# Re-timing of the start-up phase (value-weight PSUM banks, PE and ACT order, Pool pacing) and of the last iteration's transposes

A Trainium2 kernel in raw Bass, reviewed for correctness before it was run.

## The reference

~~~python
import numpy as np
import jax
import jax.numpy as jnp
def _softmax(x, axis=-1):
    return jax.nn.softmax(x, axis=axis)
def _gelu(x):
    return jax.nn.gelu(x, approximate=True)
def _silu(x):
    return jax.nn.silu(x)
def _sigmoid(x):
    return jax.nn.sigmoid(x)
def _layernorm(x, axis=-1, eps=1e-05):
    m = jnp.mean(x, axis=axis, keepdims=True)
    v = jnp.var(x, axis=axis, keepdims=True)
    return (x - m) / jnp.sqrt(v + eps)
def _scatter_add(tgt, idx, src, axis=0):
    return tgt.at[idx].add(src)
def _segment_sum(src, seg, n):
    return jax.ops.segment_sum(src, seg, n)
kernel_name = 'mk_flamingo_gated_d1_seqx_r4_d47246'
def setup_inputs(seed: int=0):
    np.random.seed(seed)
    _w = jnp.asarray
    def _rec_inputs():
        import jax
        import jax.numpy as jnp
        _rk = jax.random.key(seed)
        x = -9.806e-05 + 1 * jax.random.normal(jax.random.fold_in(_rk, 1), (4, 1024, 256), jnp.float32)
        _lenS = 1024 - jax.random.randint(jax.random.fold_in(_rk, 7), (4,), 0, max(1, 1024 // 4) + 1, jnp.int32)
        _lenS2 = 64 - jax.random.randint(jax.random.fold_in(_rk, 8), (4,), 0, max(1, 64 // 4) + 1, jnp.int32)
        _ctx_1024P = jax.random.normal(jax.random.fold_in(_rk, 11), (4, 16, 256), jnp.float32)
        _ctx_1024c = jax.random.dirichlet(jax.random.fold_in(_rk, 511), 0.3 * jnp.ones((16,), jnp.float32), (4, 64))
        _ctx_1024t = jnp.einsum('bsk,bkd->bsd', _ctx_1024c, _ctx_1024P)
        _ctx_1024t = _ctx_1024t * jax.lax.rsqrt(jnp.mean(jnp.square(_ctx_1024t)) + 1e-12) * 0.953939
        ctx_1024 = -1.52775e-05 + 0.999936 * (_ctx_1024t + 0.3 * jax.random.normal(jax.random.fold_in(_rk, 611), (4, 64, 256), jnp.float32))
        _g = jax.random.normal(jax.random.fold_in(_rk, 9001), (2, 1), jnp.float32)
        _g = jnp.sign(_g) * jnp.maximum(jnp.abs(_g), 1.0) + (_g == 0) * 1.0
        g_xattn = _g[0]
        g_ffn = _g[1]
        return (x, ctx_1024, g_xattn, g_ffn)
    x, ctx_1024, g_xattn, g_ffn = _rec_inputs()
    def _L0_xattn_setup():
        import jax, jax.numpy as jnp
        import numpy as np
        D = 256
        NUM_ITERS = 3
        EPS = 1e-06
        SCALE = D ** (-0.5)
        def rmsnorm(x, w, eps=EPS):
            return x * jax.lax.rsqrt(jnp.mean(x * x, axis=-1, keepdims=True) + eps) * w
        def gru_cell(x, h, wih, whh, bih, bhh):
            gx = x @ wih.T + bih
            gh = h @ whh.T + bhh
            xr, xz, xn = jnp.split(gx, 3, axis=-1)
            hr, hz, hn = jnp.split(gh, 3, axis=-1)
            r = jax.nn.sigmoid(xr + hr)
            z = jax.nn.sigmoid(xz + hz)
            n = jnp.tanh(xn + r * hn)
            return (1.0 - z) * n + z * h
        key = jax.random.key(seed)
        ks = jax.random.split(key, 8)
        B, K, M, d = (8, 64, 1024, D)
        w_std = d ** (-0.5)
        return {'slots': jax.random.normal(ks[0], (B, K, d), jnp.float32), 'P': jax.random.normal(ks[1], (B, M, d), jnp.float32), 'Wq': jax.random.normal(ks[2], (d, d), jnp.float32) * w_std, 'Wk': jax.random.normal(ks[3], (d, d), jnp.float32) * w_std, 'Wv': jax.random.normal(ks[4], (d, d), jnp.float32) * w_std, 'gru_wih': jax.random.normal(ks[5], (3 * d, d), jnp.float32) * w_std, 'gru_whh': jax.random.normal(ks[6], (3 * d, d), jnp.float32) * w_std, 'gru_bih': jnp.zeros((3 * d,), jnp.float32), 'gru_bhh': jnp.zeros((3 * d,), jnp.float32), 'slot_norm_w': jnp.ones((d,), jnp.float32), 'input_norm_w': jnp.ones((d,), jnp.float32)}
    _L0_xattn_all = _L0_xattn_setup()
    _L0_xattn_in = {k: v for k, v in _L0_xattn_all.items() if k in ('Wq', 'Wk', 'Wv', 'gru_wih', 'gru_whh', 'gru_bih', 'gru_bhh', 'slot_norm_w', 'input_norm_w')}
    del _L0_xattn_all
    def _L0_ffn_setup():
        import jax, jax.numpy as jnp
        import numpy as np
        import math
        E = 16
        TOP_K = 2
        D = 256
        F = 1024
        SH = 512
        key = jax.random.key(seed)
        ks = jax.random.split(key, 10)
        s = lambda k, shape, fan: jax.random.normal(k, shape, jnp.float32) / np.sqrt(fan)
        return {'x': jax.random.normal(ks[0], (32, 64, D), jnp.float32), 'gate_w': s(ks[1], (E, D), D), 'up_w': s(ks[2], (E, F, D), D), 'up_b': s(ks[3], (E, F), D), 'gw': s(ks[4], (E, F, D), D), 'gb': s(ks[5], (E, F), D), 'down_w': s(ks[6], (E, D, F), F), 'down_b': s(ks[7], (E, D), F), 'sh_gate_w': s(ks[8], (SH, D), D), 'sh_up_w': s(ks[9], (SH, D), D), 'sh_down_w': s(jax.random.fold_in(key, 11), (D, SH), SH)}
    _L0_ffn_all = _L0_ffn_setup()
    _L0_ffn_in = {k: v for k, v in _L0_ffn_all.items() if k in ('gate_w', 'up_w', 'up_b', 'gw', 'gb', 'down_w', 'down_b', 'sh_gate_w', 'sh_up_w', 'sh_down_w')}
    del _L0_ffn_all
    return {'x': x, 'ctx_1024': ctx_1024, 'g_xattn': g_xattn, 'g_ffn': g_ffn, 'L0_xattn_Wq': _L0_xattn_in['Wq'], 'L0_xattn_Wk': _L0_xattn_in['Wk'], 'L0_xattn_Wv': _L0_xattn_in['Wv'], 'L0_xattn_gru_wih': _L0_xattn_in['gru_wih'], 'L0_xattn_gru_whh': _L0_xattn_in['gru_whh'], 'L0_xattn_gru_bih': _L0_xattn_in['gru_bih'], 'L0_xattn_gru_bhh': _L0_xattn_in['gru_bhh'], 'L0_xattn_slot_norm_w': _L0_xattn_in['slot_norm_w'], 'L0_xattn_input_norm_w': _L0_xattn_in['input_norm_w'], 'L0_ffn_gate_w': _L0_ffn_in['gate_w'], 'L0_ffn_up_w': _L0_ffn_in['up_w'], 'L0_ffn_up_b': _L0_ffn_in['up_b'], 'L0_ffn_gw': _L0_ffn_in['gw'], 'L0_ffn_gb': _L0_ffn_in['gb'], 'L0_ffn_down_w': _L0_ffn_in['down_w'], 'L0_ffn_down_b': _L0_ffn_in['down_b'], 'L0_ffn_sh_gate_w': _L0_ffn_in['sh_gate_w'], 'L0_ffn_sh_up_w': _L0_ffn_in['sh_up_w'], 'L0_ffn_sh_down_w': _L0_ffn_in['sh_down_w']}
def reference(x, ctx_1024, g_xattn, g_ffn, L0_xattn_Wq, L0_xattn_Wk, L0_xattn_Wv, L0_xattn_gru_wih, L0_xattn_gru_whh, L0_xattn_gru_bih, L0_xattn_gru_bhh, L0_xattn_slot_norm_w, L0_xattn_input_norm_w, L0_ffn_gate_w, L0_ffn_up_w, L0_ffn_up_b, L0_ffn_gw, L0_ffn_gb, L0_ffn_down_w, L0_ffn_down_b, L0_ffn_sh_gate_w, L0_ffn_sh_up_w, L0_ffn_sh_down_w):
    import jax
    import jax.numpy as jnp
    def _L0_xattn_ref(slots, P, Wq, Wk, Wv, gru_wih, gru_whh, gru_bih, gru_bhh, slot_norm_w, input_norm_w):
        import jax, jax.numpy as jnp
        import numpy as np
        D = 256
        NUM_ITERS = 3
        EPS = 1e-06
        SCALE = D ** (-0.5)
        def rmsnorm(x, w, eps=EPS):
            return x * jax.lax.rsqrt(jnp.mean(x * x, axis=-1, keepdims=True) + eps) * w
        def gru_cell(x, h, wih, whh, bih, bhh):
            gx = x @ wih.T + bih
            gh = h @ whh.T + bhh
            xr, xz, xn = jnp.split(gx, 3, axis=-1)
            hr, hz, hn = jnp.split(gh, 3, axis=-1)
            r = jax.nn.sigmoid(xr + hr)
            z = jax.nn.sigmoid(xz + hz)
            n = jnp.tanh(xn + r * hn)
            return (1.0 - z) * n + z * h
        Pn = rmsnorm(P, input_norm_w)
        k_proj = Pn @ Wk.T
        v_proj = Pn @ Wv.T
        for _ in range(NUM_ITERS):
            sn = rmsnorm(slots, slot_norm_w)
            q_proj = sn @ Wq.T
            scores = jnp.einsum('bkd,bmd->bkm', q_proj, k_proj) * SCALE
            attn = jax.nn.softmax(scores, axis=-2)
            attn = attn / (jnp.sum(attn, axis=-1, keepdims=True) + EPS)
            updates = jnp.einsum('bkm,bmd->bkd', attn, v_proj)
            slots = gru_cell(updates, slots, gru_wih, gru_whh, gru_bih, gru_bhh)
        return slots
    def _L0_ffn_ref(x, gate_w, up_w, up_b, gw, gb, down_w, down_b, sh_gate_w, sh_up_w, sh_down_w):
        import jax, jax.numpy as jnp
        import numpy as np
        import math
        E = 16
        TOP_K = 2
        D = 256
        F = 1024
        SH = 512
        B, S, Dm = x.shape
        h = x.reshape(-1, Dm)
        T = h.shape[0]
        scores = jax.nn.sigmoid(h @ gate_w.T)
        cap = math.ceil(T / E * TOP_K)
        topk_score, topk_ids = jax.lax.top_k(scores.T, cap)
        xin = h[topk_ids]
        up = jnp.einsum('ecd,efd->ecf', xin, up_w) + up_b[:, None, :]
        g = jnp.einsum('ecd,efd->ecf', xin, gw) + gb[:, None, :]
        eo = jax.nn.silu(g) * up
        eo = jnp.einsum('ecf,edf->ecd', eo, down_w) + down_b[:, None, :]
        flat = (eo * topk_score[..., None]).reshape(-1, Dm)
        out = jnp.zeros_like(h).at[topk_ids.reshape(-1)].add(flat)
        out = out.reshape(B, S, Dm)
        shared = jax.nn.silu(jnp.einsum('bsd,fd->bsf', x, sh_gate_w)) * jnp.einsum('bsd,fd->bsf', x, sh_up_w)
        shared = jnp.einsum('bsf,df->bsd', shared, sh_down_w)
        return out + shared
    x = x + jnp.tanh(g_xattn[0]) * _L0_xattn_ref(_layernorm(x, axis=-1), ctx_1024, L0_xattn_Wq, L0_xattn_Wk, L0_xattn_Wv, L0_xattn_gru_wih, L0_xattn_gru_whh, L0_xattn_gru_bih, L0_xattn_gru_bhh, L0_xattn_slot_norm_w, L0_xattn_input_norm_w)
    x = x + jnp.tanh(g_ffn[0]) * _L0_ffn_ref(_layernorm(x, axis=-1), L0_ffn_gate_w, L0_ffn_up_w, L0_ffn_up_b, L0_ffn_gw, L0_ffn_gb, L0_ffn_down_w, L0_ffn_down_b, L0_ffn_sh_gate_w, L0_ffn_sh_up_w, L0_ffn_sh_down_w)
    return x
_drawn_inputs = setup_inputs
def setup_inputs(seed=0):
    import zlib
    import numpy as np
    out = dict(_drawn_inputs(seed))
    spreads = {'L0_xattn_gru_bih': (0.0, 0.1),
     'L0_xattn_gru_bhh': (0.0, 0.1),
     'L0_xattn_slot_norm_w': (1.0, 0.2),
     'L0_xattn_input_norm_w': (1.0, 0.2)}
    factors = {}
    for name, (base, spread) in spreads.items():
        noise = np.random.default_rng([zlib.crc32(name.encode()), seed]).standard_normal(out[name].shape)
        drawn = base * np.exp(spread * noise) if base else spread * noise
        out[name] = jnp.asarray(drawn.astype(out[name].dtype))
    for name, factor in factors.items():
        out[name] = (out[name] * factor).astype(out[name].dtype)
    return out
~~~

## The kernel before

This version passed the check below.

Parts that the change does not touch are left out, as marked.

~~~python
import concourse.bass as bass
from concourse import mybir
from contextlib import ExitStack
F32 = mybir.dt.float32
F32R = mybir.dt.float32r
F16 = mybir.dt.float16
I32 = mybir.dt.int32
U32 = mybir.dt.uint32
ALU = mybir.AluOpType
ACT = mybir.ActivationFunctionType
AX = mybir.AxisListType.X
P = 128
GROUP = 512
BLK = GROUP // P
RSQRT_MAGIC = 0x5F3759DF
class Steps:
    def __init__(self, eng, sem, done=0):
        self.eng, self.sem, self.n = eng, sem, done
    def add(self, ins):
        ins.then_inc(self.sem, 1)
        self.n += 1
    def wait(self):
# ... lines 23 to 33 left out
def flamingo_kernel(nc, x, ctx_tok, tanh_in, wq, wk_t, wv_t, wih_t, whh_t, vectors, gate_t,
                    w_expert, gate_b, up_b, down_b, w_shared, out):
    T, D = x.shape
    M = ctx_tok.shape[0]
    B = 4
    MB = M // B
    KC = D // P
    G = T // GROUP
    PAIRS = B // 2
    GPP = G // PAIRS
    ITERS = 3
    SCALE = float(D) ** -0.5
    RMS_EPS, LN_EPS, ATTN_EPS = 1e-6, 1e-5, 1e-6
    assert KC == 2 and MB == 64 and T // B == 2 * GROUP and GPP == 4
    NB = GPP * BLK
    LOW = 32
    NR = LOW + NB
    NT = GPP * BLK
    E = gate_t.shape[1]
    CAP = -(-T // E) * 2
    WCOL = 6 * P
    FS = w_shared.shape[1]
    FE = w_expert.shape[2]
    HALF_F = FE // 2
    LAG = 2
    BITS = 30
    EDGE = (BITS - LAG) // 2
    G_BIS = EDGE // BLK
    ROW = D + E
    BIG = 8192.0
    HALF_T = T // 2
    AW, BW = 32, 16
    NW = BLK * G
    HALVES = 2
    HW = NW // HALVES
    HC = HW * E
    RING = 4
    AHEAD = 5
    assert G * E == P and CAP == AW * BW and E % BLK == 0 and FS == BLK == 4
    with ExitStack() as whole:
        def ps(name, shape, dt=F32):
            return whole.enter_context(nc.psum_tensor(name, shape, dt))
        def sem(name):
            return whole.enter_context(nc.semaphore(name))
        START = 16512
# ... lines 79 to 95 left out
        O = 544
        END = O + 212288
# ... lines 98 to 232 left out
        HALF_S = T * 4
# ... lines 234 to 240 left out
        b_down = Region(O + 181248, O + 197632)("b_down", [P, E, D])
        side = ps("side", [P, 2, 512])
        ssq = side[:, 0, :]
        s_hi = sem("s_hi")
        s_lo = sem("s_lo")
# ... lines 246 to 248 left out
        def rows_of(b):
            return slice(b * MB, (b + 1) * MB)
        def sum_squares(pe, run, pair, g4, wait_read=None):
            pe.wait_ge(s_sq, run + 1)
            if wait_read is not None:
                pe.wait_ge(*wait_read)
# ... lines 255 to 266 left out
        W = 3 * D // 2
        FIRST = (0, 2, 1, 3)
        NORM_BY_VECTOR = (0, 2, 4, 5)
        NORM_BY_SCALAR = (1, 3, 6, 7)
        C_IDENT, C_KQ, C_MASK, C_PARTS = 3, 4, 14, 11
        C_OWN = C_MASK + 2 * GPP
        C_PICK = C_OWN + 4
# ... lines 274 to 282 left out
        m_w = sem("m_w")
        e_w = sem("e_w")
        a_whi = sem("a_whi")
        a_own = sem("a_own")
# ... lines 287 to 293 left out
        wide = ps("wide", [P, 4, 512])
        down = ps("down", [P, 2, 512])
        with ExitStack() as main:
            gate_banks = wide
            gate_r, gate_z, gate_h, gate_x = (gate_banks[:, i, :] for i in range(4))
            score = down
            rms_b = side[:, 1, :]
            csum_t = rms_b[:, P:P + NB]
            small = side[:, 0, :]
            logit = side[:, 1, :]
            egate, eup, edown, exps = wide[:, 0:2, :], wide[:, 2:4, :], down, side
            m_r, m_z, m_h, m_x = (sem(f"m_{n}") for n in "rzhx")
            a_r, a_z, a_h, a_n = (sem(f"a_{n}") for n in "rzhn")
            v_q = sem("v_q")
            v_pre, v_mix, v_new = (sem(f"v_{n}") for n in ("pre", "mix", "new"))
            v_ms = sem("v_ms")
            v_rms = sem("v_rms")
            v_rmsd = sem("v_rmsd")
            m_rmst = sem("m_rmst")
            v_diag = sem("v_diag")
            m_score, m_rms, m_csum = sem("m_score"), sem("m_rms"), sem("m_csum")
            a_rms = sem("a_rms")
            v_recd, m_rect, v_dia2, m_rec = (sem(n) for n in ("v_recd", "m_rect", "v_dia2", "m_rec"))
            v_mul, v_top, v_neg, a_exp, v_rden, v_rsum = (sem(n) for n in
                                                          ("v_mul", "v_top", "v_neg", "a_exp", "v_rden", "v_rsum"))
            v_rec, v_attn, a_attn, v_alo = sem("v_rec"), sem("v_attn"), sem("a_attn"), sem("v_alo")
            d_attn = [sem(f"d_attn{h}") for h in range(2)]
            d_first = sem("d_first")
            DMA_ATTN = 2 * 2 * 16
            v_sh1 = sem("v_sh1")
            n_x1 = sem("n_x1")
            a_pick = sem("a_pick")
            v_bias = sem("v_bias")
            POOL_LOW = ()
            small_banks = (side[:, 1, :], down[:, 0, :], down[:, 1, :], side[:, 0, :])
            vw_bank = (1, 2, 3, 0)
            def turn_banks(g):
                if g >= G1:
                    return down[:, :, :]
                first = FIRST.index(g) % 2 * KC
                return wide[:, first:first + KC, :]
            def normed(g):
                if g in NORM_BY_VECTOR:
                    return n_x, NORM_BY_VECTOR.index(g) + 1
                return n_x1, NORM_BY_SCALAR.index(g) + 1
            def norm_of(g):
                return (mv0, rstd0, shift0) if g < G1 else (mv1, rstd1, shift1)
            UNITS = 2 * G
            def tokens(pair, g4):
                g = pair * GPP + g4
                return slice(g * GROUP, (g + 1) * GROUP)
            LAST = ITERS - 1
            RUN_UNITS = ITERS * UNITS
            TURN = LAST * UNITS + 2 * GPP
            rows = nc.dram_tensor("token_rows", (T, ROW), F32, kind="Internal").ap()
            ids = nc.dram_tensor("token_ids", (E, CAP), U32, kind="Internal").ap()
            idv = ids.rearrange("(q f) (a b) -> a f q b", f=BLK, b=BW)
            hrows = rows[:, 0:D].rearrange("(g b p) d -> g p b d", b=BLK, p=P)
            orows = out.rearrange("(g b p) d -> g p b d", b=BLK, p=P)
            l_w = [sem("l_w0"), sem("l_w1")]
            l_idx, p_idx, g_in_, w_y = sem("l_idx"), sem("p_idx"), sem("gathered"), sem("w_y")
            hg = work[:, 0:4, :].rearrange("p a t -> p (a t)").rearrange("p (s b d) -> p s b d", b=BLK, d=D)
            x_ring = work[:, 4:8, :].rearrange("p a t -> p (a t)").rearrange("p (s b d) -> p s b d", b=BLK, d=D)
            above = work[:, 0, :]
            tie = work[:, 1, :]
            count = work[:, 2, :]
            taken = work[:, 3, :]
            slot = work[:, 4, :]
            ones = work[:, 5, :]
            slot_i = work[:, 6, :].bitcast(I32)
# ... lines 364 to 369 left out
            QS = E // BLK
            def digits(part, n):
                return part.bitcast(F16).rearrange("p (w q n e) -> p (w q) n e", q=QS, n=n, e=BLK)
            HOT_A, HOT_B = HC * AW // 2, HC * BW // 2
            HOT_K = HOT_A // KC
# ... lines 375 to 380 left out
            X_AGAIN = 32 + 32
# ... lines 382 to 384 left out
            v2 = sem("v2")
            v_x1, v_st, v_ln, a_norm, v_norm = (
                sem(n) for n in ("v_x1", "v_st", "v_ln", "a_norm", "v_norm"))
            a_hh, m_sub, a_hlo, v_hlo = sem("a_hh"), sem("m_sub"), sem("a_hlo"), sem("v_hlo")
            p_gw, p_sh, a_sh, p_neg, p_bit = (sem(n) for n in ("p_gw", "p_sh", "a_sh", "p_neg", "p_bit"))
# ... lines 390 to 411 left out
            def slot_banks(g):
                return (down, down, side, side, down, down, down, wide[:, 2:4, :])[g]
            def h_banks(g):
                return (side, side, side, side, side, down, wide[:, 0:2, :], down)[g]
            def h_low_done(g):
                return (a_hlo, g + 1) if g < G - 1 else (v_hlo, 1)
            CHAINS = ((0, 1, 2), (3, 4), (5,), (6,), (7,))
            CHAIN_OF = (0, 0, 0, 1, 1, 2, 3, 4)
# ... lines 420 to 429 left out
            def _(sp):
# ... lines 431 to 468 left out
                def load_x(g):
# ... lines 470 to 473 left out
                    else:
                        sp.wait_ge(v_x1, g - 1)
                    for k in range(KC):
                        sp.dma_start(x_part(g, k), xv[g][:, :, k * P:(k + 1) * P]).then_inc(l_x[g], 16)
                def store_x1(g):
                    sp.wait_ge(v_x1, g + 1)
                    for k in range(KC):
                        sp.dma_start(orows[g][:, :, k * P:(k + 1) * P],
# ... lines 482 to 555 left out
            def _(pool):
# ... lines 557 to 591 left out
                        n += 1
                assert n == C_PICK
                pool.wait_ge(n_x, 2)
                for b in range(B):
                    lo = (b % 2) * MB
                    pool.wait_ge(a_whi, 1 + b)
                    nc.gpsimd.tensor_tensor(kq_lo[:, :, b, lo:lo + MB], kq_f[:, :, b * MB:(b + 1) * MB],
                                            kq_hi[:, :, b, lo:lo + MB].bitcast(F32), ALU.subtract).then_inc(p_wlo, 1)
                pool.wait_ge(l_whh, 16)
                nc.gpsimd.tensor_copy(whh_hi[:, :, :], whh_sb[:, :, :]).then_inc(p_wlo, 1)
                pool.wait_ge(p_wlo, B + 1)
                nc.gpsimd.tensor_tensor(whh_lo[:, :, :], whh_sb[:, :, :], whh_hi[:, :, :].bitcast(F32),
                                        ALU.subtract).then_inc(p_wlo, 1)
                for pair in range(PAIRS):
                    pool.wait_ge(a_own, pair + 1)
                    if pair == 1:
                        pool.wait_ge(v_dia2, 1)
                    nc.gpsimd.tensor_tensor(vw_f[pair][:, :].bitcast(F32R), vw_f[pair][:, :],
                                            vw_own[pair][:, :].bitcast(F32), ALU.subtract).then_inc(p_own, 1)
                def low_of(g, run):
                    sl = slice(g * GROUP, (g + 1) * GROUP)
                    pool.wait_ge(s_hi, run + 1)
                    nc.gpsimd.tensor_tensor(slots_lo[:, :, sl], slots[:, :, sl], slots_hi[:, :, sl].bitcast(F32),
                                            ALU.subtract).then_inc(s_lo, 1)
                for g in POOL_LOW:
                    low_of(g, g)
                pool.wait_ge(s_lo, G)
                pool.sem_inc(s_sqk, G)
                pool.sem_inc(s_sq, G)
                for it in range(ITERS - 1):
                    for g in range(G):
                        run = it * G + g + G
                        pool.wait_ge(v_new, it * G + g + 2)
                        pool.wait_ge(s_ss, run - 1)
                        multiply(g)
                        pool.wait_ge(s_sqk, run + 1)
                        add_squares(pool, g)
                        low_of(g, run)
                def iota_select(dst, src, op, fill, base):
                    nc.gpsimd.affine_select(out=dst[:, :], in_=src[:, :], compare_op=op, fill=fill, base=base,
                                            pattern=[[1, P]], channel_multiplier=-1).then_inc(p2, 1)
                def shared_lo(f):
                    if f == 0:
                        pool.wait_ge(v_pre, LAST * UNITS + 2 * GPP + 3)
                    else:
                        pool.wait_ge(v_pre, LAST * UNITS + 2 * (GPP + f) + 2)
                    pool.wait_ge(t_tok, GPP + f)
                    pool.wait_ge(a_sh, f + 1)
                    nc.gpsimd.tensor_tensor(sh_lo[:, f, :], sh_full[:, f, :], sh_hi[:, f, :].bitcast(F32),
                                            ALU.subtract).then_inc(p_sh, 1)
                pool.wait_ge(m_x, TURN)
                pool.wait_ge(v_alo, 2 * PAIRS * ITERS)
                nc.gpsimd.memset(gw_hi[:, :, :].bitcast(F32), 0.0).then_inc(p2, 1)
                nc.gpsimd.memset(gw_lo[:, :, :].bitcast(F32), 0.0).then_inc(p2, 1)
                nc.gpsimd.memset(same_e[:, :], 0.0).then_inc(p2, 1)
                nc.gpsimd.memset(neg_f[:, :], 0.0).then_inc(p_neg, 1)
                for u in range(32):
                    nc.gpsimd.memset(bit_f[:, u:u + 1], float(1 << (29 - u)) if u < 30 else 0.0)
                    last = nc.gpsimd.memset(bit_i[:, u:u + 1], 1 << (28 - u) if u < 29 else 0)
                last.then_inc(p_bit, 1)
                pool.wait_ge(p_neg, 1)
                nc.gpsimd.affine_select(out=neg_f[:, :], in_=neg_f[:, :], compare_op=ALU.not_equal, fill=-1.0,
                                        base=0, pattern=[[-1, P]], channel_multiplier=1).then_inc(p_neg, 1)
                pool.wait_ge(p_neg, 2)
                nc.gpsimd.tensor_copy(neg_i[:, :], neg_f[:, :]).then_inc(p_neg, 1)
                pool.wait_ge(l_gw, 16)
                pool.wait_ge(p2, 2)
                nc.gpsimd.tensor_copy(gw_hi[:, :, P - E:P], gw_f[:, :, :]).then_inc(p_gw, 1)
                pool.wait_ge(p_gw, 1)
# ... lines 661 to 729 left out
            def _(pe):
                def gru_unit(it, pair, g4, c, between=None, parts=("first", "second", "attention"), early=None):
# ... lines 732 to 790 left out
                    pe.wait_ge(v_pre, u + 1)
                    from_attention(gate_x, 4 + c, True).then_inc(m_x, 1)
                def scores(s, pair, split, first=False, halves=range(2)):
                    if not first:
# ... lines 795 to 807 left out
                def turn_rms(s):
                    pe.wait_ge(v_rmsd, s + 1)
                    nc.tensor.transpose(rms_b[:, 0:P], rms_parts[:, :], ident[:, :]).then_inc(m_rmst, 1)
                def spread_rms(s, h):
                    if h == 0:
                        pe.wait_ge(v_diag, s + 1)
                    else:
                        pe.wait_ge(a_rms, 2 * s + 1)
                    if s == 0:
                        pe.wait_ge(a_pick, 1)
# ... lines 818 to 825 left out
                def turn_rec(s):
                    pe.wait_ge(v_recd, s + 1)
                    nc.tensor.transpose(rms_b[:, 0:P], rec_parts[:, :], ident[:, :]).then_inc(m_rect, 1)
                def spread_rec(s):
# ... lines 830 to 833 left out
                def half_iteration(it, pair, softmax, more):
# ... lines 835 to 839 left out
                    if softmax:
                        sum_squares(pe, first_run - 1, 1 - pair, GPP - 1, (v_ms, s))
                        scores(s, 1 - pair, (first_run - 1, first_run))
                        turn_rms(s)
                    gru_unit(it, pair, 1, 0, (lambda: spread_rms(s, 0)) if softmax else None)
                    if softmax:
                        spread_rms(s, 1)
                    gru_unit(it, pair, 1, 1)
                    if more:
                        sum_squares(pe, first_run, pair, 0, (v_ms, s + 1))
                    if turn:
                        turn_slots(0, (v_mul, 2 * s + 2))
                    gru_unit(it, pair, 2, 0, (lambda: column_sums(s)) if softmax else None)
                    def spread_after_slots():
                        if turn:
                            pe.wait_ge(v_x1, 1)
                        spread_rec(s)
                    gru_unit(it, pair, 2, 1, spread_after_slots if softmax else None,
# ... lines 858 to 860 left out
                    if turn:
                        turn_slots(1, (v_attn, 2 * s + 2))
                    gru_unit(it, pair, 3, 0)
                    gru_unit(it, pair, 3, 1, (lambda: turn_slots(2, (v_dia2, s + 1))) if turn else None)
                    if more:
                        sum_squares(pe, first_run + 2, pair, 2, (v_ms, s + 1))
# ... lines 867 to 880 left out
                def turn_block(g, k):
# ... lines 882 to 885 left out
                    return last
                def turn_slots(g, *free):
                    pe.wait_ge(v_new, LAST * G + g + 2)
                    for wait in free:
                        pe.wait_ge(*wait)
                    for k in range(KC):
                        last = turn_block(g, k)
                    last.then_inc(t_tok, 1)
                pe.wait_ge(c_pool, C_IDENT)
                pe.wait_ge(l_ctx, 16)
                for t in range(M // P):
                    for k in range(KC):
                        last = nc.tensor.transpose(small_banks[0][:, k * M + t * P:k * M + (t + 1) * P],
                                                   ctx_sb[:, t, k * P:(k + 1) * P], ident[:, :])
                last.then_inc(t_pn, 1)
                def project(bank, w, x_):
                    for j in range(KC):
                        for k in range(KC):
                            last = nc.tensor.matmul(bank[:, j * M:(j + 1) * M], w[:, k, j * P:(j + 1) * P],
                                                    x_[:, k, :], start=(k == 0), stop=(k == KC - 1))
                    last.then_inc(m_w, 1)
                def value_weights(n):
                    for k in range(KC):
                        last = nc.tensor.matmul(small_banks[vw_bank[n]][:, 0:W], vp_t[:, k, (n // 2) * P:(n // 2 + 1) * P],
                                                wih_sb[:, k, (n % 2) * W:(n % 2 + 1) * W],
                                                start=(k == 0), stop=(k == KC - 1))
                    last.then_inc(m_w, 1)
                pe.wait_ge(w_pn, 1)
                pe.wait_ge(l_wk, 16)
                project(small_banks[1], wk_sb, pn_t)
                pe.wait_ge(l_wv, 16)
                project(small_banks[2], wv_sb, pn_t)
                pe.wait_ge(e_w, 1)
                pe.wait_ge(l_wq, 16)
                project(small_banks[0], wq_sb, kp_t)
                turn_first(0)
                turn_first(2)
                pe.wait_ge(l_wih, 16)
                pe.wait_ge(e_w, 2)
                value_weights(0)
                value_weights(1)
                pe.wait_ge(e_w, 3)
                turn_rms(0)
                turn_first(1)
                turn_first(3)
                spread_rms(0, 0)
                value_weights(2)
                spread_rms(0, 1)
                pe.wait_ge(a_whi, B)
                pe.wait_ge(p_wlo, B)
                pe.wait_ge(e_w, 5)
                scores(0, 0, (2, 4), True, (0,))
                scores(0, 0, (2, 4), True, (1,))
                pe.wait_ge(a_rms, 2)
                value_weights(3)
                pe.sem_inc(s_ss, G)
                pe.wait_ge(p_wlo, B + 2)
                gru_unit(0, 0, 0, 0, None, ("first",))
                pe.wait_ge(e_w, 7)
                column_sums(0)
                turn_rec(0)
                spread_rec(0)
                gru_unit(0, 0, 0, 0, None, ("second", "attention"))
                gru_unit(0, 0, 0, 1, lambda: turn_first(4))
                turn_rms(1)
                turn_first(5)
                gru_unit(0, 0, 1, 0, lambda: turn_first(6))
                spread_rms(1, 0)
                turn_first(7)
                gru_unit(0, 0, 1, 1, lambda: spread_rms(1, 1))
                pe.wait_ge(s_s0, G)
                scores(1, 1, (G - 1, G))
                sum_squares(pe, G, 0, 0, (v_ms, 2))
                gru_unit(0, 0, 2, 0)
                gru_unit(0, 0, 2, 1)
                sum_squares(pe, G + 1, 0, 1, (v_ms, 2))
                gru_unit(0, 0, 3, 0, lambda: column_sums(1))
                gru_unit(0, 0, 3, 1, lambda: spread_rec(1), early=lambda: turn_rec(1))
                sum_squares(pe, G + 2, 0, 2, (v_ms, 2))
                half_iteration(0, 1, True, True)
                half_iteration(1, 0, True, True)
                half_iteration(1, 1, True, True)
                half_iteration(ITERS - 1, 0, True, False)
                def turn_h(g, *free):
                    if g < G - 1:
                        pe.wait_ge(a_norm, g + 1)
                    else:
                        pe.wait_ge(v_norm, 1)
                    for wait in free:
                        pe.wait_ge(*wait)
                    for b in range(BLK):
                        for k in range(KC):
                            last = nc.tensor.matmul(h_banks(g)[:, k, b * P:(b + 1) * P], hg[:, g % 2, b, k * P:(k + 1) * P],
                                                    ident[:, :], start=(b == 0), stop=(b == BLK - 1), is_transpose=True,
                                                    skip_group_check=True)
# ... lines 981 to 1006 left out
                def out_of_hidden(n, g, f):
                    pe.wait_ge(v_lo, n + 1)
                    if f == 0:
                        pe.wait_ge(a_y, g + 1)
                    for b in range(BLK):
                        tok = slice(b * P, (b + 1) * P)
                        for m, (h, w) in enumerate(((hid_hi, sh_hi), (hid_lo, sh_hi), (hid_hi, sh_lo))):
                            last = nc.tensor.matmul(down[:, b // 2, (b % 2) * D:(b % 2 + 1) * D], h[:, f, tok],
                                                    w[:, f, 4 * P:6 * P], start=(f == 0 and m == 0 and b % 2 == 0),
                                                    stop=(f == FS - 1 and m == 2), skip_group_check=True)
                    last.then_inc(m_dn, 1)
                def body(g, f, between=None):
                    n = g * FS + f
                    into_hidden(n + LAG, g + (f + LAG) // FS, (f + LAG) % FS, between)
                    out_of_hidden(n, g, f)
                def counting_body(g, f):
                    u = (g * FS + f) * 2 + LAG
                    body(g, f, lambda: count_product(u))
                    count_product(u + 1)
                def count_product(u):
                    pe.wait_ge(v_cnt, u + 1)
                    count_mm().then_inc(m_cnt, 1)
                pe.sem_inc(m_dn, FS)
                pe.sem_inc(k_dn, FE)
                def subtract_hi(g):
                    pe.wait_ge(a_hh, g + 1)
                    for k in range(KC):
                        last = nc.tensor.matmul(h_banks(g)[:, k, :], neg_i[:, :], slots_hi[:, k, group_of(g)],
                                                start=False, stop=True, skip_group_check=True)
                    last.then_inc(m_sub, 1)
                gru_unit(LAST, 1, 0, 0)
                gru_unit(LAST, 1, 0, 1, lambda: turn_slots(3, (v_x1, 3)))
                gru_unit(LAST, 1, 1, 0)
                turn_h(0, (v_x1, 4))
                pe.wait_ge(p_neg, 3)
                def turn_and_subtract():
                    turn_slots(4, (v_x1, 2))
                    subtract_hi(0)
                gru_unit(LAST, 1, 1, 1, turn_and_subtract)
                turn_h(1, (a_hlo, 1))
                gru_unit(LAST, 1, 2, 0, lambda: subtract_hi(1))
                turn_h(2, (a_hlo, 2))
                turn_slots(5, (v_x1, 5))
                gru_unit(LAST, 1, 2, 1, lambda: subtract_hi(2))
                turn_h(3, (a_hlo, 3))
                gru_unit(LAST, 1, 3, 0, lambda: subtract_hi(3))
                turn_slots(6, (v_x1, 6))
                turn_h(4, (a_hlo, 4))
                gru_unit(LAST, 1, 3, 1, lambda: subtract_hi(4))
                turn_h(5, (v_x1, 7))
                pe.wait_ge(p_gw, 2)
                pe.wait_ge(a_hlo, 5)
                router(0)
                turn_h(6, (a_r, RUN_UNITS + 1), (a_z, RUN_UNITS + 1))
                router(1)
                subtract_hi(5)
                pe.wait_ge(v_half, 1)
                pe.wait_ge(a_h, RUN_UNITS + 1)
                turn_block(G - 1, 0).then_inc(t_tok, 1)
                subtract_hi(6)
                pe.wait_ge(v_new, LAST * G + G + 1)
                pe.wait_ge(v_pre, RUN_UNITS + 1)
                turn_block(G - 1, 1).then_inc(t_tok, 1)
                for g in range(2, 7):
                    router(g)
                pe.wait_ge(p_sh, FS)
                turn_h(7, (a_hlo, 6))
                into_hidden(0, 0, 0)
                router(7).then_inc(m_log, 1)
                pe.wait_ge(p2, 3 + 2 * G + 6)
                into_hidden(1, 0, 1, lambda: count_product(0))
                for c in range(BLK):
                    last = nc.tensor.transpose(logit[:, c * P:(c + 1) * P], sg[:, c * P:(c + 1) * P], ident[:, :])
                last.then_inc(t_score, 1)
                count_product(1)
                with pe.Fori(0, G_BIS) as g:
                    for f in range(FS):
# ... lines 1084 to 1194 left out
                N = G * FS
# ... lines 1196 to 1216 left out
            def _(act):
# ... lines 1218 to 1237 left out
                def slots_high(it, pair, g4):
                    act.wait_ge(v_new, it * G + pair * GPP + g4 + 2)
                    sl = tokens(pair, g4)
                    nc.scalar.activation(slots_hi[:, :, sl], slots[:, :, sl], ACT.Copy).then_inc(s_hi, 1)
                def copy_rms(s, h, first=False):
                    act.wait_ge(m_rms, 2 * s + h + 1)
                    if not first:
                        act.wait_ge(d_attn[h], DMA_ATTN * s)
                    nc.scalar.activation(rms_c[:, h, :], rms_b[:, :], ACT.Copy).then_inc(a_rms, 1)
                def exponentials(s):
                    act.wait_ge(v_neg, s + 1)
                    nc.scalar.activation(expo[:, :], expo[:, :], ACT.Exp, bias=neg_top[:, :],
# ... lines 1250 to 1254 left out
                def half_iteration(it, pair, softmax, more=True):
# ... lines 1256 to 1266 left out
                    if softmax:
                        gru_unit(it, pair, 1, 0, lambda: copy_rms(s, 0), high(0), (lambda: copy_rms(s, 1),))
                        gru_unit(it, pair, 1, 1, None, (lambda: exponentials(s),))
                    else:
                        gru_unit(it, pair, 1, 0, None, high(0))
# ... lines 1272 to 1293 left out
                def first_high(g):
                    sl = slice(g * GROUP, (g + 1) * GROUP)
                    act.wait_ge(s_s0, FIRST.index(g) + 1)
                    nc.scalar.activation(slots_hi[:, :, sl], slots[:, :, sl], ACT.Copy).then_inc(s_hi, 1)
                def value_weights(n):
                    act.wait_ge(m_w, 4 + n)
                    nc.scalar.activation(vw_f[n // 2][:, (n % 2) * W:(n % 2 + 1) * W], small_banks[vw_bank[n]][:, 0:W],
                                         ACT.Copy, scale=ctx_rstd[:, n // 2:n // 2 + 1]).then_inc(e_w, 1)
                def own_weights(pair):
                    act.wait_ge(e_w, 5 + 2 * pair)
                    nc.scalar.activation(vw_own[pair][:, :], vw_f[pair][:, :], ACT.Copy).then_inc(a_own, 1)
                def new_high():
# ... lines 1306 to 1312 left out
                    nc.scalar.activation(ctx_sq[:, t, :], ctx_sb[:, t, :], ACT.Square,
                                         accum_out=csum[:, t:t + 1]).then_inc(c_act, 1)
                act.wait_ge(t_pn, 1)
                act.wait_ge(l_vec, 16)
                for k in range(KC):
                    last = nc.scalar.activation(pn_t[:, k, :], small_banks[0][:, k * M:(k + 1) * M], ACT.Copy,
                                                scale=vecs[:, 14 + k:15 + k])
                last.then_inc(w_pn, 1)
                act.wait_ge(m_w, 1)
                nc.scalar.activation(kp_t[:, :, :], small_banks[1], ACT.Copy).then_inc(e_w, 1)
                act.wait_ge(m_w, 2)
                nc.scalar.activation(vp_t[:, :, :], small_banks[2], ACT.Copy).then_inc(e_w, 1)
                act.wait_ge(c_pool, C_PICK)
                for r in (0, LOW):
                    last = nc.scalar.activation(pick_group[r:r + NB, :, :], pick_f[:, :, :], ACT.Copy)
                last.then_inc(a_pick, 1)
                normalise(1)
                act.wait_ge(m_w, 3)
                act.wait_ge(v_vec, 1)
                for k in range(KC):
                    last = nc.scalar.activation(kq_f[:, k, :], small_banks[0][:, k * M:(k + 1) * M], ACT.Copy,
                                                scale=scaled_w[:, k:k + 1])
                last.then_inc(e_w, 1)
                act.wait_ge(e_w, 3)
                act.wait_ge(c_pool, C_KQ)
                for b in range(B):
                    lo = (b % 2) * MB
                    nc.scalar.activation(kq_hi[:, :, b, lo:lo + MB], kq_f[:, :, b * MB:(b + 1) * MB],
                                         ACT.Copy).then_inc(a_whi, 1)
                normalise(3, range(0, 2))
                first_high(0)
                first_high(2)
                normalise(3, range(2, BLK))
                value_weights(0)
                value_weights(1)
                copy_rms(0, 0, True)
                first_high(1)
                first_high(3)
                copy_rms(0, 1, True)
                own_weights(0)
                value_weights(2)
                value_weights(3)
                exponentials(0)
                own_weights(1)
                act.wait_ge(l_g, 16)
                nc.scalar.activation(tanh_g[:, :], g_in[:, :], ACT.Tanh).then_inc(c_act, 1)
                attention_hi(0, 0)
                attention_hi(0, 1)
                act.wait_ge(v_alo, 1)
                for b in range(2):
                    act.dma_start(attn[rows_of(1 - b), 0, b, 0:GROUP].bitcast(F32), expo[rows_of(b), 0:GROUP])\
                        .then_inc(d_attn[0] if b else d_first, 16)
                act.wait_ge(v_bias, 1)
                gru_unit(0, 0, 0, 0, None, (), (lambda: normalise(6),))
                gru_unit(0, 0, 0, 1, None, (lambda: first_slots(5),), (lambda: normalise(7),))
                gru_unit(0, 0, 1, 0, lambda: first_slots(6), (lambda: copy_rms(1, 0), lambda: first_slots(7)))
                gru_unit(0, 0, 1, 1, None, (lambda: copy_rms(1, 1), new_high))
                gru_unit(0, 0, 2, 0, None, (lambda: slots_high(0, 0, 1),))
                gru_unit(0, 0, 2, 1, lambda: exponentials(1))
                gru_unit(0, 0, 3, 0, None, (lambda: slots_high(0, 0, 2),))
                gru_unit(0, 0, 3, 1, None, (lambda: attention_hi(1, 0), lambda: attention_hi(1, 1)))
                half_iteration(0, 1, True)
                half_iteration(1, 0, True)
                half_iteration(1, 1, True)
                half_iteration(ITERS - 1, 0, True, more=False)
                def shared_hi(f):
                    act.wait_ge(l_sh, 16)
                    nc.scalar.activation(sh_hi[:, f, :], sh_full[:, f, :], ACT.Copy).then_inc(a_sh, 1)
                def normalise_x1(g):
                    act.wait_ge(v_ln, CHAIN_OF[g] + 1)
                    if g >= 2:
                        act.wait_ge(w_rows[g % 2], 16 * (g // 2))
                        act.wait_ge(t_h, g - 1)
                    elif g == 0:
                        for moved in d_attn:
                            act.wait_ge(moved, DMA_ATTN * PAIRS * ITERS)
                    for b in range(BLK):
# ... lines 1390 to 1407 left out
                def scale_sums(g):
# ... lines 1409 to 1411 left out
                    nc.scalar.activation(y[:, :, :].rearrange("p b d -> p (b d)"),
                                         down[:, :, :].rearrange("p a c -> p (a c)"), ACT.Copy,
                                         scale=tanh_g[:, 1:2]).then_inc(a_y, 1)
                act.sem_inc(a_silu, 2)
# ... lines 1416 to 1500 left out
            def _(dve):
                def gru_group(it, pair, g4, first=(), second=()):
                    g = it * G + pair * GPP + g4
                    sl = tokens(pair, g4)
                    for c, between in enumerate((first, second)):
# ... lines 1506 to 1511 left out
                        dve.wait_ge(m_x, u + 1)
                        nc.vector.tensor_tensor(pre[:, :], pre[:, :], gate_x[:, :], ALU.add).then_inc(v_pre, 1)
                        for step in between:
                            step()
# ... lines 1516 to 1551 left out
                def scale_scores(s, h, first=False):
                    if not first:
                        dve.wait_ge(d_attn[h], DMA_ATTN * s)
                    dve.wait_ge(m_score, 2 * s + h + 1)
                    dve.wait_ge(a_rms, 2 * s + h + 1)
                    nc.vector.tensor_tensor(expo[:, h * GROUP:(h + 1) * GROUP], score[:, h, :], rms_c[:, h, :],
                                            ALU.mult).then_inc(v_mul, 1)
# ... lines 1559 to 1571 left out
                def csum_reciprocal(s):
# ... lines 1573 to 1576 left out
                    dve.wait_ge(v_rec, 3 * s + 2)
                    two_parts(rec_parts, rec, v_rec, 3 * (s + 1), v_recd)
                def spread_reciprocal(s):
                    dve.wait_ge(m_rect, s + 1)
# ... lines 1581 to 1598 left out
                def add_x(g, parts=range(KC)):
# ... lines 1600 to 1606 left out
                    if k == KC - 1:
                        last.then_inc(v_x1, 1)
                def statistics(g):
                    dve.wait_ge(v_x1, g + 1)
                    for t in range(g * BLK, (g + 1) * BLK):
                        nc.vector.bn_stats(stats2[:, t, :], slots[:, :, t * P:(t + 1) * P]).then_inc(v_st, 1)
# ... lines 1613 to 1772 left out
                def last_gates(g4, c, *between):
# ... lines 1774 to 1779 left out
                    dve.wait_ge(m_x, u + 1)
                    nc.vector.tensor_tensor(pre[:, :], pre[:, :], gate_x[:, :], ALU.add).then_inc(v_pre, 1)
                def mix_half(c, done):
                    u, m = LAST * UNITS + G * 2 - 2 + c, 2 * (ITERS * G - 1) + 2 * c
# ... lines 1784 to 1960 left out
                N = G * FS
# ... lines 1962 to 2051 left out
def _columns(v):
    import numpy as _np
    return _np.ascontiguousarray(_np.swapaxes(v.reshape(v.shape[:-1] + (-1, P)), -1, -2))
def _ffn_layout(gate, up, down):
    import numpy as _np
    f, d = gate.shape
    blocks, chunks = f // P, d // P
    into = [w.T.reshape(chunks, P, blocks, P)[k] for w in (gate, up) for k in range(chunks)]
    return _np.concatenate(into + [down.T.reshape(blocks, P, d).transpose(1, 0, 2)], axis=-1)
def kernel(x, ctx_1024, g_xattn, g_ffn, L0_xattn_Wq, L0_xattn_Wk, L0_xattn_Wv, L0_xattn_gru_wih, L0_xattn_gru_whh,
           L0_xattn_gru_bih, L0_xattn_gru_bhh, L0_xattn_slot_norm_w, L0_xattn_input_norm_w, L0_ffn_gate_w, L0_ffn_up_w,
# ... lines 2063 to 2092 left out
    for name, a in host.items():
        a = _np.ascontiguousarray(a)
        arrays[f"in_{name}"] = a
        args[name] = nc.dram_tensor(f"in_{name}", a.shape, mybir.dt.from_np(a.dtype), kind="ExternalInput").ap()
    out = nc.dram_tensor("out_tokens", host["x"].shape, F32, kind="ExternalOutput").ap()
# ... lines 2098 to 2101 left out
~~~

## The change

The change shortens the prologue by spreading the four value-weight products over it, instead of issuing them ahead of the first softmax. Products 1 to 3 now use banks idle at that time (`side[:, 0, :]` twice, then `gate_x`), so the RMS transpose, the first scores and the exponentials can start earlier. ACT's evacuations are reordered to match, and Pool holds one squares step until the second reciprocal is out. Near the end, PE makes two swaps, a transpose with a subtraction and two transposes with each other, so that ready work is not queued behind a later wait.

~~~diff
--- before.py
+++ after.py
@@ -324,10 +324,10 @@
             n_x1 = sem("n_x1")
             a_pick = sem("a_pick")
             v_bias = sem("v_bias")
             POOL_LOW = ()
-            small_banks = (side[:, 1, :], down[:, 0, :], down[:, 1, :], side[:, 0, :])
-            vw_bank = (1, 2, 3, 0)
+            small_banks = (side[:, 1, :], down[:, 0, :], down[:, 1, :], side[:, 0, :], gate_x)
+            vw_bank = (1, 3, 3, 4)
             def turn_banks(g):
                 if g >= G1:
                     return down[:, :, :]
                 first = FIRST.index(g) % 2 * KC
@@ -622,8 +622,10 @@
                     for g in range(G):
                         run = it * G + g + G
                         pool.wait_ge(v_new, it * G + g + 2)
                         pool.wait_ge(s_ss, run - 1)
+                        if run == G + 2:
+                            pool.wait_ge(v_recd, 2)
                         multiply(g)
                         pool.wait_ge(s_sqk, run + 1)
                         add_squares(pool, g)
                         low_of(g, run)
@@ -922,28 +924,27 @@
                 turn_first(2)
                 pe.wait_ge(l_wih, 16)
                 pe.wait_ge(e_w, 2)
                 value_weights(0)
-                value_weights(1)
-                pe.wait_ge(e_w, 3)
                 turn_rms(0)
                 turn_first(1)
                 turn_first(3)
                 spread_rms(0, 0)
-                value_weights(2)
-                spread_rms(0, 1)
+                pe.wait_ge(e_w, 3)
+                value_weights(1)
                 pe.wait_ge(a_whi, B)
                 pe.wait_ge(p_wlo, B)
-                pe.wait_ge(e_w, 5)
+                pe.wait_ge(e_w, 4)
                 scores(0, 0, (2, 4), True, (0,))
+                spread_rms(0, 1)
                 scores(0, 0, (2, 4), True, (1,))
-                pe.wait_ge(a_rms, 2)
-                value_weights(3)
                 pe.sem_inc(s_ss, G)
                 pe.wait_ge(p_wlo, B + 2)
                 gru_unit(0, 0, 0, 0, None, ("first",))
-                pe.wait_ge(e_w, 7)
+                pe.wait_ge(e_w, 5)
+                value_weights(2)
                 column_sums(0)
+                value_weights(3)
                 turn_rec(0)
                 spread_rec(0)
                 gru_unit(0, 0, 0, 0, None, ("second", "attention"))
                 gru_unit(0, 0, 0, 1, lambda: turn_first(4))
@@ -1039,15 +1040,15 @@
                 gru_unit(LAST, 1, 1, 0)
                 turn_h(0, (v_x1, 4))
                 pe.wait_ge(p_neg, 3)
                 def turn_and_subtract():
+                    subtract_hi(0)
                     turn_slots(4, (v_x1, 2))
-                    subtract_hi(0)
                 gru_unit(LAST, 1, 1, 1, turn_and_subtract)
                 turn_h(1, (a_hlo, 1))
                 gru_unit(LAST, 1, 2, 0, lambda: subtract_hi(1))
+                turn_slots(5, (v_x1, 5))
                 turn_h(2, (a_hlo, 2))
-                turn_slots(5, (v_x1, 5))
                 gru_unit(LAST, 1, 2, 1, lambda: subtract_hi(2))
                 turn_h(3, (a_hlo, 3))
                 gru_unit(LAST, 1, 3, 0, lambda: subtract_hi(3))
                 turn_slots(6, (v_x1, 6))
@@ -1343,17 +1344,17 @@
                 first_high(0)
                 first_high(2)
                 normalise(3, range(2, BLK))
                 value_weights(0)
-                value_weights(1)
-                copy_rms(0, 0, True)
                 first_high(1)
                 first_high(3)
+                copy_rms(0, 0, True)
                 copy_rms(0, 1, True)
+                value_weights(1)
                 own_weights(0)
+                exponentials(0)
                 value_weights(2)
                 value_weights(3)
-                exponentials(0)
                 own_weights(1)
                 act.wait_ge(l_g, 16)
                 nc.scalar.activation(tanh_g[:, :], g_in[:, :], ACT.Tanh).then_inc(c_act, 1)
                 attention_hi(0, 0)
~~~

## The check

The check is the build for the chip, then a run in the instruction-level simulator with its race detector on. The run must end, and the outputs must be finite and agree with the reference within bounds. The ways it can end:

A. it passes
B. a data race: two accesses to the same memory (SBUF, PSUM or DRAM) that nothing orders, a PSUM bank conflict among them
C. a semaphore race: a wait that different increments can meet, or an increment or clear that is not ordered with a wait and can change what the wait sees
D. deadlock or hang: instructions wait on each other for ever, whether the build finds the cycle, the simulator stops, or the run times out
E. NaN or inf turns up in an output or on the way
F. wrong values: finite, but they differ from the reference by more than the check allows
G. a read of memory that was never written or still holds another tile's data, or an access out of bounds
H. the build refuses the kernel: no space, an operand or instruction that the hardware rules do not allow, or a check of the builder such as low-precision accumulation
I. the chip stops the program with an error

## The review, before the run

Bank names: S0/S1 are `side[:, 0/1, :]`, D0/D1 are `down`, and X is `gate_x` (`wide[:, 3, :]`).

**S1: q projection against `turn_rms(0)` (least trust).**
- `project(small_banks[0], wq_sb, kp_t)` fills all 512 columns of S1. ACT drains it into `kq_f` in two reads of 256 columns, and the second read raises `e_w` to 3.
- `turn_rms(0)` writes `rms_b[:, 0:P]`, columns 0–127 of the same S1. The old code had `pe.wait_ge(e_w, 3)` directly ahead of it. Now that wait comes after `spread_rms(0, 0)`.
- PE's visible waits before `turn_rms(0)` are `c_pool`, `w_pn` 1, `e_w` 1 and 2, `n_x` 1 and 2 through `normed`, the loads, and `v_rmsd` 1. ACT reaches `e_w` 2 at `vp_t`, before the pick copies, `normalise(1)` and the `kq_f` copies.
- `v_rmsd` comes from DVE. For the first softmax it can be derived from the layernorm statistics, and nothing visible makes that chain wait for `kq_f`. A hidden DVE wait on `s_hi` would close the hole, but no shown line does.
- `spread_rms(0, 0)` is covered. It follows `turn_first(3)`, whose `n_x1` 2 comes from ACT after its own `act.wait_ge(e_w, 3)`. Only the transpose is exposed.
- In its new place the wait guards nothing. `value_weights(1)` writes S0, and `a_whi` B already implies `e_w` 3. The Trainium skill's PSUM page says a PE write and an ACT read on one bank and quadrant must be ordered, whatever the columns.

**Other banks in the prologue.**
- D0: `value_weights(0)` is drained at `e_w` 4, and PE waits for 4 before the first score half. Safe.
- D1: it now holds only the value projection, drained at `e_w` 2. Safe for the second score half.
- S0: `value_weights(1)` is drained at `e_w` 5, and PE waits for 5 before `value_weights(2)`. The next writer is `sum_squares(pe, G, ...)`. It waits on squares of new slots, which follow gate activations that ACT issues after draining `value_weights(2)`. Safe.
- X: `turn_first(3)` was drained by `s_lo` 4, which the second score half needs. `value_weights(3)` is drained at `e_w` 7. `own_weights(1)` waits for 7 and precedes `attention_hi` on ACT, so the first `from_attention(gate_x, ...)` is ordered behind it.
- S1 at `column_sums(0)`: the explicit `a_rms` 2 wait is gone. The exponentials need `v_neg`, which needs both `scale_scores`, and the second of those waits for `a_rms` 2. Safe.

**Counts and deadlock.**
- `m_w` still reaches 4+n for product n, and `e_w` reaches 4+n on its drain. PE and ACT keep product order 0 to 3.
- ACT now runs `first_high(1)` and `first_high(3)` ahead of `copy_rms(0, 0)`. PE issues both transposes before `spread_rms(0, 0)`. This closes unless DVE scales scores before copying out group 1, which is unlikely.
- `spread_rms(0, 1)` needs `a_rms` 1, which needs only `m_rms` 1. `exponentials(0)` does not need products 2 or 3. No cycle.
- Pool's new wait applies at run 10 (G = 8). `v_recd` 2 needs `column_sums(1)`, which precedes `sum_squares(pe, G + 2, ...)` on PE. `turn_rec(1)` already waits for `v_recd` 2. No cycle.

**Last iteration.**
- `subtract_hi(0)` writes `side` and `turn_slots(4, ...)` writes `down`. Both keep their waits.
- ACT cannot need group 4 before `a_hh` 1, because `normalise_x1(3)` waits for `t_h` 2, which PE raises later.
- `turn_slots(5, (v_x1, 5))` writes `down` and `turn_h(2, ...)` writes `side`. The swap is sound if `add_x(4)` does not wait on `t_h` 3, and nothing shown says it does.

**Layouts and numerics.** The 384 fp32 columns of `W` fit one bank. Arithmetic and dtypes are unchanged. An early transpose could also corrupt `kq_f`, but a race report would come first.

Chances: A 34%, B 55%, C 1%, D 5%, E 1%, F 2%, G 1%, H 1%, I 0%.

Forecast: B.

## The result

The version failed with a data race.

~~~text
PsumBankConflict: PSUM bank conflict (core 0): PE WRITE(side) and the earlier Activation READ(side) both use PSUM bank 1, partitions 0-31, and nothing orders them: the earlier instruction is Activation instruction #16 and engine PE is only synchronized with Activation instructions through #8. Two engines may not access one 2048-byte PSUM bank within the same 32-partition quadrant at the same time, reads included and whether or not their bytes overlap (here partitions 0-127 on Activation and 0-127 on PE): the bank is one single-ported RAM per partition and the hardware does not arbitrate. On trn2 the NEFF runs to completion and NRT reports TRAINIUM_NC_ERROR_TYPE_PSUM_COLLISION (NRT_EXEC_COMPLETED_WITH_ERR, code 1004), a colliding read can return corrupted data and a colliding Activation or DVE write is mostly dropped; measured for every pairing of a PE write, an Activation read or write and a DVE read or write in one block, clean across quadrants and across banks. Order the two with a semaphore wait, or put them on different banks. (neuron-cc's scheduler fences such pairs, in a pass concourse does not run; Tile serializes the accesses to each PSUM bank.)
Prior Instruction I-4664 : ACT Activation out=[dt.float32@kq_f_157_set+256:[[512, 128], [1, 256]]] in=[dt.float32@side_set+768:[[1024, 128], [1, 256]], 0, dt.float32@scaled_w_164_set+1:[[2, 128], [1, 1]], 0] func=ActivationFunctionType.Copy  update:S[e_w]++1
Current Instruction I-944 :  PE Matmult wait:S[v_rmsd]>=1 out=[dt.float32@side_set+512:[[1024, 128], [1, 128]]] in=[dt.float32@ident_49_set:[[128, 128], [1, 128]], dt.float32@rms_parts_79_set:[[128, 128], [1, 128]]] start_tensor_calc=True stop_tensor_calc=True is_transpose=True tile_size=(128, 128) tile_position=(0, 0)  update:S[m_rmst]++1
~~~

## The repair

A later version passed the same check. Against the failing version:

~~~diff
--- before.py
+++ after.py
@@ -919,23 +919,23 @@
                 project(small_banks[2], wv_sb, pn_t)
                 pe.wait_ge(e_w, 1)
                 pe.wait_ge(l_wq, 16)
                 project(small_banks[0], wq_sb, kp_t)
                 turn_first(0)
                 turn_first(2)
                 pe.wait_ge(l_wih, 16)
                 pe.wait_ge(e_w, 2)
                 value_weights(0)
+                pe.wait_ge(e_w, 3)
                 turn_rms(0)
                 turn_first(1)
                 turn_first(3)
                 spread_rms(0, 0)
-                pe.wait_ge(e_w, 3)
                 value_weights(1)
                 pe.wait_ge(a_whi, B)
                 pe.wait_ge(p_wlo, B)
                 pe.wait_ge(e_w, 4)
                 scores(0, 0, (2, 4), True, (0,))
                 spread_rms(0, 1)
                 scores(0, 0, (2, 4), True, (1,))
                 pe.sem_inc(s_ss, G)
                 pe.wait_ge(p_wlo, B + 2)
~~~

## Which parts matter

Each of these was run through the same check:

- only the part of the repair at lines 928 to 928 (from `turn_rms(0)`) of the failing version: passed the check
- only the part of the repair at lines 932 to 932 (from `pe.wait_ge(e_w, 3)`) of the failing version: failed with a data race, as before

## Why

**The fault.** The bank is `side[:, 1, :]`, which is both `small_banks[0]` and `rms_b`. Three of the steps that use it in the prologue matter here.

- PE runs `project(small_banks[0], wq_sb, kp_t)`. With KC = 2 and M = 256, this fills all 512 columns.
- ACT drains it with `nc.scalar.activation(kq_f[:, k, :], small_banks[0][:, k * M:(k + 1) * M], ...)` for k = 0 and 1. Only the second read carries the increment that takes `e_w` from 2 to 3.
- PE runs `turn_rms(0)`, which transposes into `rms_b[:, 0:P]`, columns 0 to 127 of the same bank.

The passing version had `pe.wait_ge(e_w, 3)` directly ahead of `turn_rms(0)`. It stood between `value_weights(1)` and `turn_rms(0)`, and it ordered the third step behind the second. The change moved `value_weights(1)` later and took the wait along, to below `spread_rms(0, 0)`. The transpose now runs before the wait.

**How the message comes about.** `side` has 1024 fp32 per partition. The earlier instruction reads `side_set+768` for 256 elements, which is columns 256 to 511 of bank 1: the k = 1 read into `kq_f+256`. The current instruction writes `side_set+512` for 128 elements and waits only for `v_rmsd`.

The tool says PE is synchronized with ACT through #8 and the read is #16. Between the `vp_t` drain, which raises `e_w` to 2, and that read, the code issues two `pick_group` copies, `normalise(1)` and the two `kq_f` reads. If `normalise(1)` issues four instructions, one per block, and waits are not counted, that makes 2 + 4 + 2 = 8. So #8 would be the `vp_t` drain, matching PE's last visible ACT wait, `pe.wait_ge(e_w, 2)`. The body of `normalise` is left out, so this count is an inference.

The bytes of the named pair do not overlap; sharing the bank and quadrants is enough. The k = 0 read comes just before it on ACT, so it lies beyond #8 too, and its columns 0 to 255 do overlap the transpose.

The `v_rmsd` wait does not help. The message shows that what precedes it on DVE carries no knowledge of the `kq_f` reads. `act.wait_ge(v_vec, 1)` runs the other way, holding ACT for DVE.

**The repair.** The wait inserted before `turn_rms(0)` is the cure. Added alone, with the old wait left in place, it passed. PE then cannot start the transpose until both reads have finished, so this is real ordering rather than silence.

Deleting the later wait is tidying. Done alone, it failed with the same race. Once the earlier wait exists, the later one can never block.

The new banks for `value_weights`, ACT's new order, Pool's wait on `v_recd` and the swaps in the last iteration all remain in the version that passed. None of them causes this failure.

**Not settled.** The runs do not show whether `spread_rms(0, 0)` would also have been reported without the early wait. The code suggests `turn_first(3)` orders it through `n_x1`, but part of that path is left out. They also do not show how close in time the read and the write came.

## On a chip

It could do harm on a chip whenever the transpose meets either read: the Trainium skill's PSUM page says a PE write against a ScalarE read in one bank and quadrant raises `PSUM_COLLISION`, status 1004, and that the reads mostly return wrong data. By the code, a transpose that lands before the k = 0 read would also replace part of the projection that feeds `kq_f`. Whether the two meet depends on timing that no run above shows.

## The review in hindsight

The review was right in both letter and place. The deciding step was to look up what the moved wait had protected, instead of accepting its new neighbour: "`turn_rms(0)` writes `rms_b[:, 0:P]`, columns 0–127 of the same S1. The old code had `pe.wait_ge(e_w, 3)` directly ahead of it."

It then listed PE's remaining waits, found none past `e_w` 2, and noted that the wait in its new place "guards nothing". The passing repair drops the wait from there, but with the earlier wait in place that does not test the claim.

The open question on this race was whether DVE's path to `v_rmsd` picks up a later ACT increment such as `s_hi`. Those lines are left out, the review said so, and the 34% it left on A fits that. The tool message settles it: PE knew ACT only through #8. No step of the review is contradicted by the runs.

## What to carry to other kernels

When a reordering moves a semaphore wait, list every later instruction the wait was ordering, not just the one it moves with. Here the wait between `value_weights(1)` and `turn_rms(0)` was what kept `turn_rms(0)` off a bank that ACT was still draining. Resolve PSUM aliases to physical banks first (`small_banks[0]` and `rms_b` are one bank), because the Trainium skill's PSUM page requires ordering per bank and quadrant even when columns are disjoint. A wait on the producer of a matmul's input need not order the matmul behind whoever is still reading the bank it writes.
